# A change to a kernel

A Trainium2 kernel in raw Bass. Each change is traced through the code before it is run; then its result is given, and at the end why.

## The inputs

From the reference program:

~~~python
kernel_name = 'mk_flamingo_gated_d2_seqx_r8_8a06e5'
~~~

The reference program's inputs, by name, type and shape:

~~~text
x: float32 [2, 512, 128]
ctx_1024: float32 [2, 77, 128]
g_xattn: float32 [2]
g_ffn: float32 [2]
L0_xattn_Wq: float32 [128, 128]
L0_xattn_bq: float32 [128]
L0_xattn_Wk: float32 [128, 128]
L0_xattn_bk: float32 [128]
L0_xattn_Wv: float32 [128, 128]
L0_xattn_bv: float32 [128]
L0_xattn_Wp: float32 [128, 128]
L0_xattn_bp: float32 [128]
L0_ffn_W1: float32 [8, 128, 512]
L0_ffn_b1: float32 [8, 512]
L0_ffn_W2: float32 [8, 512, 128]
L0_ffn_b2: float32 [8, 128]
L0_ffn_Wr: float32 [128, 8]
L0_ffn_br: float32 [8]
L1_xattn_Wq: float32 [128, 128]
L1_xattn_bq: float32 [128]
L1_xattn_Wk: float32 [128, 128]
L1_xattn_bk: float32 [128]
L1_xattn_Wv: float32 [128, 128]
L1_xattn_bv: float32 [128]
L1_xattn_Wo: float32 [128, 128]
L1_xattn_bo: float32 [128]
L1_ffn_ln_w: float32 [128]
L1_ffn_ln_b: float32 [128]
L1_ffn_router_w: float32 [128, 8]
L1_ffn_gate_w: float32 [8, 128, 256]
L1_ffn_up_w: float32 [8, 128, 256]
L1_ffn_down_w: float32 [8, 256, 128]
L1_ffn_sh_gate: float32 [128, 256]
L1_ffn_sh_up: float32 [128, 256]
L1_ffn_sh_down: float32 [256, 128]
~~~

## The kernel

This version passes the check below. Parts that the changes do not touch are left out, as marked.

~~~python
from contextlib import ExitStack
import numpy as np
import concourse.bass as bass
from concourse import mybir
ALU = mybir.AluOpType
ACT = mybir.ActivationFunctionType
AX = mybir.AxisListType
F32 = mybir.dt.float32
F32R = mybir.dt.float32r
P = 128
B, T, C, S = 2, 512, 128, 77
H, D = 16, 8
TB = T // P
NTILE = B * TB
NE, HID = 8, 512
CH0 = HID // P
INTER = 256
# ... lines 18 to 29 left out
for _name, _w in (("ident", P), ("ones", P), ("heads", P), ("hmask", H), ("rank", NE), ("power", TB),
# ... lines 31 to 34 left out
EARLY, KEPT = AT["pick"], AT["spread"]
B1 = NE * CH0
# ... lines 37 to 43 stand in the diff
             if CLASS_AT[c] + j * KEYS[c] < (k + 1) * P and CLASS_AT[c] + (j + 1) * KEYS[c] > k * P]
    return slots[0], slots[-1] + 1
def constants():
    a = np.zeros((P, NCONST), np.float32)
    p = np.arange(P)
    a[p, AT["ident"] + p] = 1
    a[:, AT["ones"]:AT["ones"] + P] = 1
    a[:, AT["heads"]:AT["heads"] + P] = p[:, None] // D == p[None, :] // D
    for c in range(NC):
        for j in range(SLOTS):
            h, i = c + NC * j, c * SLOTS + j
            a[:, AT["hmask"] + i] = p // D == h
            for n in range(KEYS[c]):
                q = CLASS_AT[c] + j * KEYS[c] + n
                a[n * STRIDE[c], AT["pick"] + q] = 1
                at = AT["vmask"] + q // P * VW + i * (D + 1)
                a[q % P, at:at + D + 1] = 1
    a[:, AT["rank"]:AT["rank"] + NE] = NE - np.arange(NE)
    a[:, AT["power"]:AT["power"] + TB] = -0.5
    for e in range(NE):
        for r in (e, NE + e):
# ... lines 65 to 87 stand in the diff
    n = u // CH1 + 2
    if u % CH1:
        return None
# ... lines 91 to 98 stand in the diff
        def sem(name):
            return stack.enter_context(nc.semaphore(name))
        bank = [stack.enter_context(nc.psum_tensor(f"bank{i}", [P, 512], F32)) for i in range(8)]
# ... lines 102 to 104 left out
        ident, headm, ones = K("ident", P), K("heads", P), K("ones", P)
        X = sb("X", [P, B, TB, C])
        ctx_sb = sb("ctx_sb", [S, B, C])
        accT = sb("accT", [P, B, T])
        wraw = accT[:, :, :].rearrange("p b (i c) -> p (b i) c", c=C)
# ... lines 110 to 123 stand in the diff
        veps = sb("veps", [P, TB])
        rstd = sb("rstd", [P, TB])
        xn = sb("xn", [P, TB, C])
        xnT = sb("xnT", [P, B, T])
# ... lines 128 to 157 left out
        wT = sb("wT", [2 * NE, B, T], F32R)
        spreadr = sb("spreadr", [2 * NE, NE * P], F32R)
        a_in = [sb(f"a_in{i}", [P, HID]) for i in range(NRAW)]
        b_in = [sb(f"b_in{i}", [P, CH0 * C]) for i in range(NRAW)]
        wa = [[sb(f"wa_{p}{i}", [P, HID], F32R) for p in ("hi", "lo")] for i in range(NE + 1)]
# ... lines 163 to 169 stand in the diff
        prodbuf = sb("prodbuf", [P, 2 * T])
        prod = [prodbuf[:, i * T:(i + 1) * T] for i in range(2)]
        spread_raw = prodbuf[0:2 * NE, :]
# ... lines 173 to 191 stand in the diff
        def wide(ap, n=D):
            return ap.unsqueeze(2).to_broadcast([ap.shape[0], ap.shape[1], n])
# ... lines 194 to 197 left out
        def steps(k, u, own):
            for name, step in own.items():
                if name in PACE[max(k, 1)] and (u is None or PACE[k][name] == u):
                    step(k)
# ... lines 202 to 211 stand in the diff
                    sp.dma_start(spread_raw, const[0:2 * NE, KEPT:]).then_inc(s["const3_in"], 16)
                if i >= NRAW:
                    p = i - NRAW
                    sp.wait_ge(s["conv0"] if p < NE else s["conv1"], p + 1 if p < NE else p - NE + 1)
                a, d, r = a_in[i % NRAW], b_in[i % NRAW], w_in[i % NRAW]
                if i < NE:
                    sp.dma_start(a[:, :], w1[i]).then_inc(r, 16)
# ... lines 219 to 230 stand in the diff
            sp.wait_ge(s["out_done"], 16 * B)
        @block.gpsimd
        def _(pool):
# ... lines 234 to 237 left out
            def rest0(e):
                pool.wait_ge(s["conv0_hi"], e + 1)
                a, d = a_in[e % NRAW], b_in[e % NRAW]
                pool.tensor_tensor(wa[e][1][:, :], a[:, :], wa[e][0][:, :].bitcast(F32), ALU.subtract)
                pool.tensor_tensor(wd[e][1][:, :], d[:, :], wd[e][0][:, :].bitcast(F32), ALU.subtract).then_inc(s["conv0"], 1)
            def split1(n):
                pool.wait_ge(w_in[(NE + n) % NRAW], loaded(NE + n))
                if n > 0:
                    pool.wait_ge(s["down_done"], U0 + CH0 * n)
                a, d, m = a_in[(NE + n) % NRAW], b_in[(NE + n) % NRAW], (n - 1) % (NE + 1)
                pool.tensor_copy(wa[m][0][:, :], a[:, :]).then_inc(s["conv1_hi"], 1)
                pool.tensor_copy(wd[m][0][:, 0:CH1 * C], d[:, 0:CH1 * C]).then_inc(s["conv1_hi"], 1)
                pool.wait_ge(s["conv1_hi"], 2 * n + 2)
                pool.tensor_tensor(wa[m][1][:, :], a[:, :], wa[m][0][:, :].bitcast(F32), ALU.subtract)
                pool.tensor_tensor(wd[m][1][:, 0:CH1 * C], d[:, 0:CH1 * C], wd[m][0][:, 0:CH1 * C].bitcast(F32),
                                   ALU.subtract).then_inc(s["conv1"], 1)
            def accumulate(j):
                b = j // NE
                pool.wait_ge(s["mult_done"], j + 1)
                pool.wait_ge(s["acc_init"], b + 1)
                if j > 0:
                    pool.wait_ge(s["accum_done"], j)
                pool.tensor_tensor(accT[:, b, :], accT[:, b, :], prod[j % 2][:, :], ALU.add).then_inc(s["accum_done"], 1)
            pool.wait_ge(s["const_in"], 16)
# ... lines 262 to 268 left out
            for j in range(2 * NE):
                accumulate(j)
                if j == 2:
                    power(3)
                if j == NE - 1:
                    power(4)
                    split1(0)
                if j == 2 * NE - 2:
                    power(5)
                if j >= NE:
                    split1(j - NE + 1)
            def low_x(w):
                pool.wait_ge(s["xwhi_done"], w + 1)
                pool.tensor_tensor(xwlo[w % 2][:, :], xw[w % 2][:, :], xwhi[w % 2][:, :].bitcast(F32), ALU.subtract)\
                    .then_inc(s["xwlo_done"], 1)
# ... lines 284 to 289 stand in the diff
                if v < U1:
                    steps(3, v, own)
        @block.tensor
        def _(pe):
# ... lines 294 to 302 left out
                return last
            pe.wait_ge(s["const_in"], 16)
# ... lines 305 to 316 stand in the diff
                turn4(ps, flat(xn[:, :, :])).then_inc(s["xnT_ps"], 1)
            def turn_x(k):
                turn_norm(2 * k, bank[4] if k < 2 else bank[7])
            def queries(k):
                pe.wait_ge(s["xnT_done"], 2 * k + 1)
                for t in range(TB):
                    o = bank[5][:, t * C:(t + 1) * C]
                    pe.matmul(o, xnT[:, k, t * P:(t + 1) * P], WT[:, 0, :], start=True, stop=False)
                    last = pe.matmul(o, ones[0:1, :], BQ0, start=False, stop=True)
                last.then_inc(s["q_ps"], 1)
            def turn_q(k):
# ... lines 328 to 330 left out
            def output(k):
# ... lines 332 to 335 left out
                for t in range(TB):
# ... lines 337 to 342 left out
                    last = pe.matmul(o, ones[0:1, :], BP0 if k < 2 else BO1, start=False, stop=True)
                last.then_inc(s["y_ps"], 1)
            def turn_r(k):
# ... lines 346 to 351 stand in the diff
                    if k < 2:
                        last = pe.matmul(o, ones[0:1, :], BR, start=False, stop=True)
                last.then_inc(s["lg_ps"], 1)
            def turn_w(k):
# ... lines 356 to 360 left out
            def b2_sum(k):
                pe.wait_ge(s["wT_done"], k + 1)
                pe.matmul(bank[4][:, :], b2x2[:, :], wT[:, k, :].bitcast(F32), start=True, stop=True).then_inc(s["b2_ps"], 1)
            def back(k):
                pe.wait_ge(s["accum_done"], NE * (k - 1))
                turn4(bank[6], accT[:, k % B, :]).then_inc(s["back_ps"], 1)
            def qt(k):
                pe.wait_ge(s["xnT_done"], 2 * k + 1)
                pe.matmul(bank[6][:, :], WT[:, 4, :], xnT[:, k % B, :], start=True, stop=True).then_inc(s["qt_ps"], 1)
            def scores(k, i):
                n = (k - 2) * TB + i
                a, c = pair(n)
# ... lines 373 to 382 stand in the diff
            def turn_p(k, i):
# ... lines 384 to 391 stand in the diff
                last.then_inc(s["pt_ps"], 1)
            def pv(k, i):
                n = (k - 2) * TB + i
                pe.wait_ge(s["pt_done"], n + 1)
                if n == 0:
                    pe.wait_ge(s["vb_done"], 1)
                for m in range(SCH):
                    w = min(P, SCORES - m * P)
                    lo, hi = heads_of(m)
                    last = pe.matmul(pair(n)[1][:, P + lo * (D + 1):P + hi * (D + 1)], PT[n % 2][0:w, m * P:(m + 1) * P],
                                     Vb[0:w, k % B, m, lo * (D + 1):hi * (D + 1)], start=m == 0, stop=m == SCH - 1,
                                     skip_group_check=True)
                last.then_inc(s["pv_ps"], 1)
            def turn_o(k):
# ... lines 406 to 417 stand in the diff
            pe.wait_ge(s["cx_done"], 3)
            queries(0)
            for m, bias in ((1, BK0), (2, BV0)):
                for b in range(B):
                    o = bank[3][0:S, ((m - 1) * B + b) * C:((m - 1) * B + b + 1) * C]
                    pe.matmul(o, ctxT[:, b * S:(b + 1) * S], WT[:, m, :], start=True, stop=False)
                    pe.matmul(o, ones[0:1, 0:S], bias, start=False, stop=True).then_inc(s["kv_ps"], 1)
# ... lines 425 to 443 left out
            pe.wait_ge(s["const2_in"], 16)
# ... lines 445 to 451 left out
            pe.wait_ge(s["spread_set"], 1)
            def up(u):
                b, e, c = u // U0, u // CH0 % NE, u % CH0
                if u < U0 and c == 0:
                    pe.wait_ge(s["conv0"], e + 1)
# ... lines 457 to 461 left out
                if u >= 2:
                    pe.wait_ge(s["gelu_done"], u - 1)
                mm3(bank[u % 2][:, :], [p[:, c * P:(c + 1) * P] for p in wa[e]], (xhi[:, b, :], xlo[:, b, :]),
                    True, True).then_inc(s["up_done"], 1)
            def spread(j):
                if j >= 2:
                    pe.wait_ge(s["mult_done"], j - 1)
                pe.wait_ge(s["wT_done"], j // NE + 1)
                pe.matmul(bank[2 + j % 2][:, :], spreadr[:, j % NE * P:(j % NE + 1) * P], wT[:, j // NE, :],
                          start=True, stop=True).then_inc(s["wb_ps"], 1)
            def down(u):
                j, c = u // CH0, u % CH0
                pe.wait_ge(s["lo_done"], u + 1)
                if c == 0:
                    pe.wait_ge(s["wb_done"], j + 1)
                mm3(bank[2 + j % 2][:, :], [p[:, c * C:(c + 1) * C] for p in wd[j % NE]],
                    (hhi[u % NH][:, :], hlo[u % NH][:, :]), c == 0, c == CH0 - 1).then_inc(s["down_done"], 1)
            up(0)
# ... lines 480 to 491 stand in the diff
                    pe.wait_ge(s["conv1"], n + 1)
                if n == 0:
                    pe.wait_ge(s["split_hi"], B + b + 1)
                    pe.wait_ge(s["split_lo"], B + b + 1)
                    xs = (xhi[:, b, :], xlo[:, b, :])
                else:
                    w = b * NE + n - 1
                    pe.wait_ge(s["xwlo_done"], w + 1)
                    xs = (xwhi[w % 2][:, :], xwlo[w % 2][:, :])
                if v >= 2:
                    pe.wait_ge(s["hm_done"], v - 1)
                for m in range(2):
                    ws = [p[:, m * INTER + c * P:m * INTER + (c + 1) * P] for p in wa[(n - 1) % (NE + 1)]]
                    last = mm3(bank[v % 2 * 2 + m][:, :], ws, xs, True, True)
                last.then_inc(s["gu_done"], 1)
            def spread1(w):
                if w > 0:
                    pe.wait_ge(s["xw_done"], w)
                pe.wait_ge(s["wT_done"], B + w // NE + 1)
                pe.matmul(bank[5][:, :], spreadr[:, w % NE * P:(w % NE + 1) * P], wT[:, w // NE, :],
# ... lines 512 to 518 stand in the diff
                    (hhi[v % NH][:, :], hlo[v % NH][:, :]), v % U1 == 0, v % U1 == U1 - 1).then_inc(s["dn_done"], 1)
            def final(b):
                pe.wait_ge(s["moe_done"], b + 1)
# ... lines 522 to 528 stand in the diff
            for v in range(2 * U1):
# ... lines 530 to 532 left out
                if v < U1:
# ... lines 534 to 560 stand in the diff
                act.copy(wd[e][0][:, :], b_in[e % NRAW][:, :]).then_inc(s["conv0_hi"], 1)
            def evac_x(k):
                act.wait_ge(s["xnT_ps"], 2 * k + 1)
                act.copy(xnT[:, k % B, :], (bank[4] if k < 2 else bank[7])[:, :]).then_inc(s["xnT_done"], 1)
            def q_exp(k):
                act.wait_ge(s["qsub_done"], k + 1)
                act.activation(qe[:, :], qe[:, :], ACT.Exp).then_inc(s["qexp_done"], 1)
            def evac_q(k):
                act.wait_ge(s["qT_ps"], k + 1)
                act.copy(q1T[:, :], bank[6][:, :]).then_inc(s["qT_done"], 1)
                act.copy(q2T[:, :], bank[7][:, :]).then_inc(s["qT_done"], 1)
            def evac_r(k):
                act.wait_ge(s["xnT_ps"], 2 * k + 2)
                affine = dict(scale=LNW, bias=LNB) if k >= 2 else {}
# ... lines 575 to 577 left out
            def r_exp(k):
# ... lines 579 to 583 left out
            def evac_w(k):
                act.wait_ge(s["wT_ps"], k + 1)
                act.copy(wT[:, k % B, :], bank[7 if k < 2 else 6][0:2 * NE, :]).then_inc(s["wT_done"], 1)
            def acc_init(k):
                act.wait_ge(s["b2_ps"], k + 1)
                act.copy(accT[:, k, :], bank[4][:, :]).then_inc(s["acc_init"], 1)
            def evac_qt(k):
                act.wait_ge(s["qt_ps"], k - 1)
                act.activation(QT[:, :], bank[6][:, :], ACT.Identity, bias=BQ1).then_inc(s["qt_done"], 1)
            def p_exp(k, g):
                g += (k - 2) * 2
                act.wait_ge(s["sub_done"], 2 * g + 2)
                d = sdbuf[g % 2][:, :]
                act.activation(d, d, ACT.Exp, scale=SCALE).then_inc(s["p_done"], 1)
            def evac_p(k, i):
                n = (k - 2) * TB + i
                a, c = pair(n)
                w = SCORES - 4 * P
                act.wait_ge(s["pt_ps"], n + 1)
                act.copy(PT[n % 2][:, 0:4 * P], a[:, :])
                act.copy(PT[n % 2][0:w, 4 * P:], c[0:w, 0:P]).then_inc(s["pt_done"], 1)
            def evac_o(k):
# ... lines 606 to 615 stand in the diff
            act.copy(vcols[:, :], bank[2][:, 160:160 + VECS]).then_inc(s["cx_done"], 1)
            act.activation(tg[:, :], bank[2][:, 224:228], ACT.Tanh).then_inc(s["cx_done"], 1)
            for i in range(2):
                act.wait_ge(s["wt_ps"], 4 * (i + 1))
                act.copy(flat(WT[:, 4 * i:4 * i + 4, :]), bank[i][:, :]).then_inc(s["wt_done"], 1)
            evac_x(0)
            act.wait_ge(s["kmax_done"], 1)
            act.copy(vs[:, :], bank[3][0:S, B * C:2 * B * C]).then_inc(s["v_done"], 1)
            q_exp(0)
            act.activation(kd[:, :, :], kd[:, :, :], ACT.Exp).then_inc(s["kexp_done"], 1)
            act.wait_ge(s["k1_ps"], 1)
            act.activation(KT[:, :], bank[2][:, 0:B * S], ACT.Identity, bias=BK1).then_inc(s["k1_done"], 1)
            act.copy(V1[:, :], bank[2][0:S, 160:160 + B * C]).then_inc(s["k1_done"], 1)
            high0(0)
            act.wait_ge(s["m2_ps"], B)
            act.copy(flat(M2[:, :, :]), bank[1][:, 0:B * C]).then_inc(s["m2_done"], 1)
# ... lines 632 to 634 left out
            act.wait_ge(s["const3_in"], 16)
            act.copy(spreadr[:, :], spread_raw).then_inc(s["spread_set"], 1)
# ... lines 637 to 639 left out
            r_exp(0)
            evac_w(0)
            acc_init(0)
            def spread_in(j):
                act.wait_ge(s["wb_ps"], j + 1)
                if j >= 2:
                    act.wait_ge(s["mult_done"], j - 1)
                act.copy(wb[j % 2][:, :], bank[2 + j % 2][:, :]).then_inc(s["wb_done"], 1)
            spread_in(0)
# ... lines 649 to 665 stand in the diff
                    act.wait_ge(s["gu_done"], used(w - 2))
                act.copy(xwhi[w % 2][:, :], xw[w % 2][:, :]).then_inc(s["xwhi_done"], 1)
            def silu(v):
                act.wait_ge(s["gu_done"], v + 1)
                if v >= 2:
                    act.wait_ge(s["hm_done"], v - 1)
                act.activation(sg[v % 2][:, :], bank[v % 2 * 2][:, :], ACT.Silu).then_inc(s["silu_done"], 1)
            def hm_hi(v):
# ... lines 674 to 680 stand in the diff
            silu(0)
            xw_hi(0)
# ... lines 683 to 691 stand in the diff
                if v < U1:
                    steps(3, v, own)
            moe(1)
        @block.vector
        def _(dve):
# ... lines 697 to 717 left out
            def residual(ps, b, gate):
                xb = flat(X[:, b, :, :])
                dve.scalar_tensor_tensor(xb, ps, tg[:, gate:gate + 1], xb, ALU.mult, ALU.add).then_inc(s["x_done"], 1)
# ... lines 721 to 725 left out
            def q_sub(k):
                dve.wait_ge(s["q_ps"], k + 1)
                head_softmax(grp(qe[:, :]), grp(bank[5][:, :]), qm[:, :]).then_inc(s["qsub_done"], 1)
            def q_norm(k):
# ... lines 730 to 736 left out
                for i, q in enumerate((q1, q2)):
                    dve.tensor_tensor(grp(q[:, :]), grp(qe[:, :]), wide(qs[:, i, :]), ALU.mult).then_inc(s["qsm_done"], 1)
            def resid(k):
# ... lines 740 to 742 left out
            def low(k):
# ... lines 744 to 746 left out
            def route(k):
# ... lines 748 to 756 left out
                else:
                    dve.tensor_reduce(rs[:, 0, :], lg[:, :, :], AX.X, ALU.max).then_inc(s["rsub_done"], 1)
# ... lines 759 to 764 left out
            def weights(k):
# ... lines 766 to 779 left out
            def resid_b(k):
# ... lines 781 to 785 left out
            def sub(k, i):
                n = (k - 2) * TB + i
                dve.wait_ge(s["sc_ps"], n + 1)
                src = [class_of(pair(n)[c > 0], c, CLASS_AT[c] - (FIRST if c else 0)) for c in range(NC)]
                for c in range(NC):
                    last = dve.tensor_reduce(smax[:, n, c * SLOTS:(c + 1) * SLOTS], src[c], AX.X, ALU.max)
                link(last)
                if n >= 4:
                    dve.wait_ge(s["pt_ps"], n - 3)
                for c in range(NC):
                    last = dve.tensor_tensor(class_of(sd[n // 2 % 2][:, n % 2, :], c, CLASS_AT[c]), src[c],
                                             wide(smax[:, n, c * SLOTS:(c + 1) * SLOTS], KEYS[c]), ALU.subtract)
                last.then_inc(s["sub_done"], 1)
            def att(k, i):
                n = (k - 2) * TB + i
                dve.wait_ge(s["pv_ps"], n + 1)
                o = pair(n)[1][:, P:P + VW].rearrange("p (c j v) -> p c j v", c=NC, v=D + 1)
                rec = orec[:, n, :].rearrange("p (c j) -> p c j", c=NC)
                link(dve.reciprocal(rec, o[:, :, :, D]))
# ... lines 805 to 815 stand in the diff
            normalise(0)
            q_sub(0)
            dve.wait_ge(s["kv_ps"], 2 * B)
            head_softmax(kd[:, :, :], grp(bank[3][0:S, 0:B * C]), km[:, :]).then_inc(s["kmax_done"], 1)
            dve.wait_ge(s["kexp_done"], 1)
            link(dve.tensor_reduce(km[:, :], kd[:, :, :], AX.X, ALU.add))
            link(dve.reciprocal(kr[:, :], km[:, :]))
            dve.tensor_tensor(grp(ks[:, :]), kd[:, :, :], wide(kr[:, :]), ALU.mult).then_inc(s["ksm_done"], 1)
            dve.wait_ge(s["kc_ps"], B)
            dve.tensor_copy(flat(kcum[:, :, :]), bank[0][:, 0:B * C]).then_inc(s["kvt_done"], 1)
            dve.tensor_tensor(KVT[:, :, :], grp(bank[0][:, B * C:2 * B * C], C),
                              headm.unsqueeze(1).to_broadcast([P, B, C]), ALU.mult).then_inc(s["kvt_done"], 1)
            dve.wait_ge(s["kvt_done"], 2)
            q_norm(0)
            dve.wait_ge(s["k1_done"], 2)
            for b in range(B):
                for c in range(NC):
                    n = KEYS[c]
                    key = KT[:, b * S:(b + 1) * S][:, 0:S:STRIDE[c]].unsqueeze(1).to_broadcast([P, SLOTS, n])
                    last = dve.tensor_tensor(class_of(Kb[:, b, :], c, CLASS_AT[c]), key,
                                             wide(K("hmask", H)[:, c * SLOTS:(c + 1) * SLOTS], n), ALU.mult)
            last.then_inc(s["kb_done"], 1)
            resid(0)
            normalise(1)
            layer_stats(1)
            mask = K("vmask", SCH * VW).rearrange("p (k v) -> p k v", k=SCH)
            dve.wait_ge(s["const2_in"], 16)
            for m in range(SCH):
# ... lines 844 to 858 left out
            weights(0)
            dve.wait_ge(s["xnT_ps"], 2)
            normalise(2)
            def weigh(j):
                dve.wait_ge(s["down_done"], CH0 * (j + 1))
                dve.wait_ge(s["wb_done"], j + 1)
                if j >= 2:
                    dve.wait_ge(s["accum_done"], j - 1)
                dve.tensor_tensor(prod[j % 2][:, :], bank[2 + j % 2][:, :], wb[j % 2][:, :], ALU.mult)\
# ... lines 868 to 880 stand in the diff
                    dve.wait_ge(s["gu_done"], used(w - 2))
                if w == 0:
                    dve.wait_ge(s["accum_done"], 2 * NE)
# ... lines 884 to 896 stand in the diff
                dve.tensor_tensor(z, bank[6 + b][:, :], flat(X[:, b, :, :]), ALU.add).then_inc(s["z_done"], 1)
                dve.wait_ge(s["z_done"], b + 1)
                residual(z, b, 3)
# ... lines 900 to 928 stand in the diff
    build(nc, *args, out)
    r = _run(nc, [arrays], core_ids=[0])
    return r.results[0]["out"]
~~~

## The check

Each version is built for the chip and then run in the instruction-level simulator with its race detector on. The run must end, and the outputs must be finite and agree with the reference within bounds. A version can fail by a data race, a semaphore race, a deadlock, NaN or inf, wrong values, a read of memory that it has not written, or a refusal by the build. The simulator fills memory that was never written with NaN and refuses most reads of bytes that still belong to an earlier tile.

## Change 1, to the kernel above

~~~diff
--- before.py
+++ after.py
@@ -37,7 +37,8 @@
 VECS = B1 + 4
 U0 = NE * CH0
 U1 = (NE + 1) * CH1
-NH = 3
+NHF = 2
+NH = 4
 NRAW = 3
 def heads_of(k):
     slots = [c * SLOTS + j for c in range(NC) for j in range(SLOTS)
@@ -65,23 +66,22 @@
             a[r, AT["spread"] + e * P:AT["spread"] + (e + 1) * P] = 1
     return a
 PACE = {
-    1: dict(turn_x=1, evac_x=2, queries=3, q_sub=4, q_exp=5, q_norm=7, turn_q=11, evac_q=12, output=13, resid=14,
-            power_r=14, norm_r=16, turn_r=17, evac_r=18, low=19, logits=19, route=20, r_exp=21, weights=22,
-            turn_w=24, evac_w=25, b2=26, acc_init=27),
-    2: dict(back=3, resid_b=4, power_x=4, norm_x=5, turn_x=6, evac_x=7, qt=8, evac_qt=9,
-            scores_0=10, scores_1=10, sub_0=11, sub_1=12, exp_0=13, turn_p0=14, evac_p0=15, pv_0=15, att_0=16,
-            turn_p1=16, evac_p1=16, pv_1=17, att_1=18,
-            scores_2=17, scores_3=18, sub_2=19, sub_3=20, exp_1=21, turn_p2=22, evac_p2=23, pv_2=23, att_2=24,
-            turn_p3=24, evac_p3=24, pv_3=25, att_3=26,
-            turn_o=26, evac_o=27, output=27, resid=28, power_r=28, norm_r=30, turn_r=30, evac_r=31, low=40, logits=40,
-            route=40, r_exp=40, weights=40, turn_w=40, evac_w=40),
-    3: dict(back=0, resid_b=0, power_x=0, norm_x=1, turn_x=2, evac_x=2, qt=2, evac_qt=3,
-            scores_0=3, sub_0=4, scores_1=4, sub_1=5, exp_0=5, turn_p0=6, evac_p0=6, pv_0=6, att_0=7,
-            turn_p1=7, evac_p1=7, pv_1=7, att_1=8,
-            scores_2=8, sub_2=8, scores_3=9, sub_3=9, exp_1=10, turn_p2=10, evac_p2=10, pv_2=11, att_2=11,
-            turn_p3=11, evac_p3=11, pv_3=12, att_3=12,
-            turn_o=13, evac_o=13, output=13, resid=13, power_r=13, norm_r=14, turn_r=14, evac_r=14, low=14,
-            logits=14, route=15, r_exp=15, weights=15, turn_w=15, evac_w=15),
+    1: dict(turn_x=1, evac_x=2, queries=3, q_sub=4, q_exp=5, q_norm=7, turn_q=10, evac_q=11, output=12, resid=13,
+            power_r=13, norm_r=15, turn_r=16, evac_r=17, low=18, logits=18, route=19, r_exp=20, weights=21,
+            turn_w=23, evac_w=24, b2=25, acc_init=26),
+    2: dict(back=3, resid_b=4, power_x=4, norm_x=6, turn_x=7, evac_x=8, qt=8, evac_qt=9,
+            scores_0=10, scores_1=10, sub_0=10, sub_1=11, scores_2=11, scores_3=12, sub_2=12, sub_3=13,
+            exp_0=13, exp_1=13, turn_p0=14, evac_p0=14, turn_p1=15, evac_p1=15, pv_0=15, att_0=16,
+            turn_p2=17, evac_p2=17, pv_1=16, att_1=17, turn_p3=18, evac_p3=18, pv_2=18, att_2=19, pv_3=19, att_3=20,
+            turn_o=21, evac_o=21, output=22, resid=23, power_r=23, norm_r=25, turn_r=26, evac_r=26, low=27, logits=27,
+            route=28, r_exp=28, weights=29, turn_w=30, evac_w=30),
+    3: dict(back=0, resid_b=0, power_x=0, norm_x=1, turn_x=2, evac_x=2, qt=3, evac_qt=3,
+            scores_0=4, sub_0=4, scores_1=4, sub_1=4, scores_2=5, sub_2=5, scores_3=5, sub_3=5,
+            exp_0=6, exp_1=6, turn_p0=6, evac_p0=6, pv_0=7, att_0=7,
+            turn_p1=7, evac_p1=7, pv_1=8, att_1=8, turn_p2=8, evac_p2=8, pv_2=9, att_2=9,
+            turn_p3=9, evac_p3=9, pv_3=10, att_3=10,
+            turn_o=11, evac_o=11, output=12, resid=12, power_r=12, norm_r=13, turn_r=13, evac_r=13, low=14,
+            logits=14, route=14, r_exp=15, weights=15, turn_w=15, evac_w=15),
 }
 def routed_at(v):
     b, u = v // U1, v % U1
@@ -91,8 +91,7 @@
     return b * NE + n - 1 if n <= NE else NE if (b == 0 and n == NE + 2) else None
 def used(w):
     return w // NE * U1 + CH1 * (w % NE + 2)
-def build(nc, const, x, ctx, gx, gf, wq0, bq0, wk0, bk0, wv0, bv0, wp0, bp0, w1, b1, w2, b2, wr, br,
-          wq1, bq1, wk1, bk1, wv1, bv1, wo1, bo1, lnw, lnb, rw, gw, uw, dw, shg, shu, shd, out):
+def build(nc, const, x, ctx, attn_w, cols, rows, router_w, b2_twice, w1, w2, gate_up_w, down_w, out):
     with ExitStack() as stack:
         def sb(name, shape, dt=F32):
             return stack.enter_context(nc.sbuf_tensor(name, shape, dt))
@@ -110,14 +109,13 @@
         WT = sb("WT", [P, 8, C])
         vrows = sb("vrows", [VECS, P])
         vcols = sb("vcols", [P, VECS])
-        brow = sb("brow", [1, 6 * C + NE])
-        grow = sb("grow", [1, 4])
+        brow = sb("brow", [1, 6 * C + NE + 4])
         tg = sb("tg", [P, 4])
         wr_sb = sb("wr_sb", [P, 2, NE])
         b2x2 = sb("b2x2", [2 * NE, C])
         ctxT = sb("ctxT", [P, B * S])
         BQ0, BK0, BV0, BP0, BV1, BO1 = [brow[0:1, i * C:(i + 1) * C] for i in range(6)]
-        BR = brow[0:1, 6 * C:6 * C + NE]
+        BR, gates = brow[0:1, 6 * C:6 * C + NE], brow[0:1, 6 * C + NE:]
         BQ1, BK1, LNW, LNB = [vcols[:, B1 + i:B1 + i + 1] for i in range(4)]
         stats = sb("stats", [P, TB, 6])
         mv = sb("mv", [P, TB, 2])
@@ -163,7 +161,7 @@
         wd = [[sb(f"wd_{p}{i}", [P, CH0 * C if i < NE else CH1 * C], F32R) for p in ("hi", "lo")] for i in range(NE + 1)]
         xhi = sb("xhi", [P, B, T], F32R)
         xlo = sb("xlo", [P, B, T], F32R)
-        hf = [sb(f"hf{i}", [P, T]) for i in range(NH)]
+        hf = [sb(f"hf{i}", [P, T]) for i in range(NHF)]
         hhi = [sb(f"hhi{i}", [P, T], F32R) for i in range(NH)]
         hlo = [sb(f"hlo{i}", [P, T], F32R) for i in range(NH)]
         wb = [sb(f"wb{i}", [P, T]) for i in range(2)]
@@ -173,19 +171,19 @@
         xw, sg = wb, prod
         xwhi = [sb(f"xwhi{i}", [P, T], F32R) for i in range(2)]
         xwlo = [sb(f"xwlo{i}", [P, T], F32R) for i in range(2)]
-        names = """const_in const2_in const3_in x_in ctx_in raw_in vec_in small_in spread_set
+        names = """const_in const2_in const3_in x_in ctx_in raw_in vec_in row_in small_in spread_set
             wt_ps wt_done cx_ps cx_done kv_ps kmax_done kexp_done ksm_done v_done kc_ps kvt_done m2_ps m2_done
             k1_ps k1_done kb_done vsel_ps vb_done
             veps_done rstd_done xn_done xnT_ps xnT_done q_ps qsub_done qexp_done mchain qsm_done qT_ps qT_done y_ps x_done
             split_hi split_lo lg_ps rsub_done rexp_done wfirst w_done wT_ps wT_done b2_ps acc_init
-            conv0_hi conv0 up_done gelu_done lo_done down_done wb_ps wb_done mult_done accum_done
+            conv0_hi conv0 up_done gelu_done hi_done lo_done down_done wb_ps wb_done mult_done accum_done
             back_ps qt_ps qt_done sc_ps sub_done p_done pt_ps pt_done pv_ps o_done oT_ps oT_done chain pchain
-            conv1_hi conv1 gu_done silu_done hm_done hmhi_done hmlo_done dn_done wb1_ps xw_done xwhi_done xwlo_done
+            conv1_hi conv1 gu_done silu_done hm_done hmhi_done lo_even lo_odd dn_done wb1_ps xw_done xwhi_done xwlo_done
             moe_done fin_ps z_done out_done""".split()
         s = {n: sem(n) for n in names}
         w_in = [sem(f"w_in{i}") for i in range(NRAW)]
         def loaded(i):
-            return sum(16 * (2 if n < NE else 3) for n in range(i % NRAW, i + 1, NRAW))
+            return 32 * (i // NRAW + 1)
         block = stack.enter_context(nc.Block())
         def grp(ap, n=D):
             return ap.rearrange("p (g d) -> p g d", d=n)
@@ -202,10 +200,10 @@
         @block.sync
         def _(sp):
             sp.dma_start(cst[:, 0:EARLY], const[:, 0:EARLY]).then_inc(s["const_in"], 16)
-            for b in range(B):
-                sp.dma_start(X[:, b, :, :], x[b].rearrange("(p t) c -> p t c", t=TB)).then_inc(s["x_in"], 16)
-            for i, w in enumerate((wq0, wk0, wv0, wp0, wq1, wk1, wv1, wo1)):
-                sp.dma_start(wraw[:, i, :], w).then_inc(s["raw_in"], 16)
+            for i in range(2):
+                sp.dma_start(X[:, i, :, :], x[i].rearrange("(p t) c -> p t c", t=TB)).then_inc(s["x_in"], 16)
+                sp.dma_start(wraw[:, 4 * i:4 * i + 4, :], attn_w[4 * i:4 * i + 4].rearrange("w p c -> p w c"))\
+                  .then_inc(s["raw_in"], 16)
             for i in range(NE + NE + 1):
                 if i == 1:
                     sp.dma_start(cst[:, EARLY:], const[:, EARLY:KEPT]).then_inc(s["const2_in"], 16)
@@ -219,12 +217,9 @@
                     sp.dma_start(d[:, :].rearrange("p (k d) -> p k d", k=CH0),
                                  w2[i].rearrange("(k p) d -> p k d", p=P)).then_inc(r, 16)
                 else:
-                    n = i - NE
-                    g, u, o = (shg, shu, shd) if n == 0 else (gw[n - 1], uw[n - 1], dw[n - 1])
-                    sp.dma_start(a[:, 0:INTER], g).then_inc(r, 16)
-                    sp.dma_start(a[:, INTER:], u).then_inc(r, 16)
+                    sp.dma_start(a[:, :], gate_up_w[i - NE]).then_inc(r, 16)
                     sp.dma_start(d[:, 0:CH1 * C].rearrange("p (k d) -> p k d", k=CH1),
-                                 o.rearrange("(k p) d -> p k d", p=P)).then_inc(r, 16)
+                                 down_w[i - NE].rearrange("(k p) d -> p k d", p=P)).then_inc(r, 16)
             for b in range(B):
                 sp.wait_ge(s["x_done"], 3 * B + b + 1)
                 sp.dma_start(out[b].rearrange("(p t) c -> p t c", t=TB), X[:, b, :, :]).then_inc(s["out_done"], 16)
@@ -284,6 +279,10 @@
             own = {"power_x": lambda k: power(2 * k), "power_r": lambda k: power(2 * k + 1)}
             low_x(0)
             for v in range(2 * U1):
+                if v % 2 == 0:
+                    pool.wait_ge(s["hmhi_done"], v + 1)
+                    pool.tensor_tensor(hlo[v % NH][:, :], hf[v % NHF][:, :], hhi[v % NH][:, :].bitcast(F32), ALU.subtract)\
+                        .then_inc(s["lo_even"], 1)
                 w = routed_at(v)
                 if w is not None:
                     low_x(w)
@@ -305,12 +304,13 @@
             pe.wait_ge(s["ctx_in"], 16)
             for b in range(B):
                 turn(bank[2][:, b * S:(b + 1) * S], ctx_sb[:, b, :], S).then_inc(s["cx_ps"], 1)
-            pe.wait_ge(s["vec_in"], 16 * 5)
+            pe.wait_ge(s["vec_in"], 16)
             turn(bank[2][:, 160:160 + VECS], vrows[:, :], VECS).then_inc(s["cx_ps"], 1)
-            pe.wait_ge(s["small_in"], 16 * 13)
-            pe.matmul(bank[2][:, 224:228], ones[0:1, :], grow[:, :], start=True, stop=True).then_inc(s["cx_ps"], 1)
-            pe.wait_ge(s["raw_in"], 16 * 8)
+            pe.wait_ge(s["row_in"], 16)
+            pe.matmul(bank[2][:, 224:228], ones[0:1, :], gates, start=True, stop=True).then_inc(s["cx_ps"], 1)
             for i in range(8):
+                if i % 4 == 0:
+                    pe.wait_ge(s["raw_in"], 16 * (i // 4 + 1))
                 turn(bank[i // 4][:, i % 4 * C:(i % 4 + 1) * C], wraw[:, i, :]).then_inc(s["wt_ps"], 1)
             def turn_norm(n, ps):
                 pe.wait_ge(s["xn_done"], n + 1)
@@ -346,6 +346,8 @@
                 turn_norm(2 * k + 1, bank[5] if k < 2 else bank[6])
             def logits(k):
                 pe.wait_ge(s["xnT_done"], 2 * k + 2)
+                if k == 0:
+                    pe.wait_ge(s["small_in"], 16 * 2)
                 for t in range(TB):
                     o = bank[6 if k < 2 else 7][:, t * NE:(t + 1) * NE]
                     last = pe.matmul(o, xnT[:, k % B, t * P:(t + 1) * P], wr_sb[:, k // 2, :], start=True, stop=k >= 2)
@@ -373,10 +375,8 @@
                 pe.wait_ge(s["qt_done"], k - 1)
                 if n == 0:
                     pe.wait_ge(s["kb_done"], 1)
-                if n in (2, 3):
-                    pe.wait_ge(s["o_done"], n - 1)
-                if n > TB:
-                    pe.wait_ge(s["sub_done" if n % 2 else "o_done"], n)
+                if i >= (2 if k == 2 else 1):
+                    pe.wait_ge(s["sub_done"], n - 1 if k == 2 else n)
                 q = QT[:, i * P:(i + 1) * P]
                 pe.matmul(a[:, 0:FIRST], q, Kb[:, k % B, 0:FIRST], start=True, stop=True)
                 pe.matmul(c[:, 0:SCORES - FIRST], q, Kb[:, k % B, FIRST:], start=True, stop=True).then_inc(s["sc_ps"], 1)
@@ -384,8 +384,9 @@
                 n = (k - 2) * TB + i
                 ps = pair(n)
                 pe.wait_ge(s["p_done"], n // 2 + 1)
-                if n >= TB and n % 2:
-                    pe.wait_ge(s["o_done"], n)
+                pe.wait_ge(s["sub_done"], TB * (k - 1))
+                if i >= (2 if k == 2 else 1):
+                    pe.wait_ge(s["o_done"], n - 1 if k == 2 else n)
                 for m in range(SCH):
                     w = min(P, SCORES - m * P)
                     last = turn(ps[m // 4][0:w, m % 4 * P:(m % 4 + 1) * P], sd[n // 2 % 2][:, n % 2, m * P:m * P + w])
@@ -406,12 +407,10 @@
                 pe.wait_ge(s["o_done"], TB * (k - 1))
                 turn4(bank[6], oo).then_inc(s["oT_ps"], 1)
             own = dict(back=back, turn_x=turn_x, queries=queries, turn_q=turn_q, qt=qt)
-            for g in range(2):
-                for i in (2 * g, 2 * g + 1):
-                    own[f"scores_{i}"] = lambda k, i=i: scores(k, i)
-                for i in (2 * g, 2 * g + 1):
-                    own[f"turn_p{i}"] = lambda k, i=i: turn_p(k, i)
-                    own[f"pv_{i}"] = lambda k, i=i: pv(k, i)
+            own.update({f"scores_{i}": lambda k, i=i: scores(k, i) for i in range(TB)})
+            for i in range(TB):
+                own[f"turn_p{i}"] = lambda k, i=i: turn_p(k, i)
+                own[f"pv_{i}"] = lambda k, i=i: pv(k, i)
             own.update(turn_o=turn_o, output=output, turn_r=turn_r, logits=logits, turn_w=turn_w, b2=b2_sum)
             turn_x(0)
             pe.wait_ge(s["wt_done"], 2)
@@ -480,12 +479,14 @@
             up(1)
             spread(0)
             for u in range(2 * U0):
-                if u % CH0 == 2 and u // CH0 + 1 < 2 * NE:
+                if u % CH0 == 3 and u // CH0 + 1 < 2 * NE:
                     spread(u // CH0 + 1)
                 steps(u // U0 + 1, u % U0, own)
                 if u + 2 < 2 * U0:
                     up(u + 2)
-                down(u)
+                if u >= 1:
+                    down(u - 1)
+            down(2 * U0 - 1)
             def gate_up(v):
                 b, n, c = v // U1, v // CH1 % (NE + 1), v % CH1
                 if b == 0 and c == 0:
@@ -512,7 +513,7 @@
                           start=True, stop=True).then_inc(s["wb1_ps"], 1)
             def down1(v):
                 b, n, c = v // U1, v // CH1 % (NE + 1), v % CH1
-                pe.wait_ge(s["hmlo_done"], v + 1)
+                pe.wait_ge(s["lo_odd" if v % 2 else "lo_even"], v // 2 + 1)
                 if v == U1:
                     pe.wait_ge(s["moe_done"], 1)
                 mm3(bank[4][:, :], [p[:, c * C:(c + 1) * C] for p in wd[(n - 1) % (NE + 1)]],
@@ -522,7 +523,6 @@
                 if b == 0:
                     pe.wait_ge(s["wT_done"], 2 * B)
                 turn4(bank[6 + b], accT[:, b, :]).then_inc(s["fin_ps"], 1)
-            steps(2, 40, own)
             gate_up(0)
             gate_up(1)
             spread1(0)
@@ -534,27 +534,19 @@
                     steps(3, v, own)
                 if v + 2 < 2 * U1:
                     gate_up(v + 2)
-                down1(v)
-                if v == U1 + 1:
+                if v >= 1:
+                    down1(v - 1)
+                if v == U1 + 2:
                     final(0)
+            down1(2 * U1 - 1)
             final(1)
         @block.scalar
         def _(act):
-            def row(v):
-                return v.rearrange("(a n) -> a n", a=1)
             act.dma_start(ctx_sb[:, :, :], ctx.rearrange("b s c -> s b c")).then_inc(s["ctx_in"], 16)
-            act.dma_start(vrows[0:B1, :], b1.rearrange("e (k p) -> (e k) p", p=P)).then_inc(s["vec_in"], 16)
-            for i, v in enumerate((bq1, bk1, lnw, lnb)):
-                act.dma_start(vrows[B1 + i:B1 + i + 1, :], row(v)).then_inc(s["vec_in"], 16)
-            for i, v in enumerate((bq0, bk0, bv0, bp0, bv1, bo1)):
-                act.dma_start(brow[0:1, i * C:(i + 1) * C], row(v)).then_inc(s["small_in"], 16)
-            act.dma_start(BR, row(br)).then_inc(s["small_in"], 16)
-            act.dma_start(grow[0:1, 0:2], row(gx)).then_inc(s["small_in"], 16)
-            act.dma_start(grow[0:1, 2:4], row(gf)).then_inc(s["small_in"], 16)
-            act.dma_start(wr_sb[:, 0, :], wr).then_inc(s["small_in"], 16)
-            act.dma_start(wr_sb[:, 1, :], rw).then_inc(s["small_in"], 16)
-            for i in range(2):
-                act.dma_start(b2x2[i * NE:(i + 1) * NE, :], b2).then_inc(s["small_in"], 16)
+            act.dma_start(vrows[:, :], cols).then_inc(s["vec_in"], 16)
+            act.dma_start(brow[:, :], rows).then_inc(s["row_in"], 16)
+            act.dma_start(wr_sb[:, :, :], router_w.rearrange("p (l e) -> p l e", l=2)).then_inc(s["small_in"], 16)
+            act.dma_start(b2x2[:, :], b2_twice).then_inc(s["small_in"], 16)
             def high0(e):
                 act.wait_ge(w_in[e % NRAW], loaded(e))
                 act.copy(wa[e][0][:, :], a_in[e % NRAW][:, :])
@@ -606,10 +598,8 @@
                 act.wait_ge(s["oT_ps"], k - 1)
                 act.copy(oT[:, :], bank[6][:, :]).then_inc(s["oT_done"], 1)
             own = dict(evac_x=evac_x, q_exp=q_exp, evac_q=evac_q, evac_qt=evac_qt)
-            for g in range(2):
-                own[f"exp_{g}"] = lambda k, g=g: p_exp(k, g)
-                for i in (2 * g, 2 * g + 1):
-                    own[f"evac_p{i}"] = lambda k, i=i: evac_p(k, i)
+            own.update({f"exp_{g}": lambda k, g=g: p_exp(k, g) for g in range(2)})
+            own.update({f"evac_p{i}": lambda k, i=i: evac_p(k, i) for i in range(TB)})
             own.update(evac_o=evac_o, evac_r=evac_r, r_exp=r_exp, evac_w=evac_w, acc_init=acc_init)
             act.wait_ge(s["cx_ps"], 4)
             act.copy(ctxT[:, :], bank[2][:, 0:B * S]).then_inc(s["cx_done"], 1)
@@ -649,17 +639,19 @@
             for u in range(2 * U0):
                 e, c = u // CH0 % NE, u % CH0
                 act.wait_ge(s["up_done"], u + 1)
-                if u >= NH:
-                    act.wait_ge(s["down_done"], u - NH + 1)
                 bias = vcols[:, e * CH0 + c:e * CH0 + c + 1]
-                act.activation(hhi[u % NH][:, :], bank[u % 2][:, :], ACT.Gelu, bias=bias)
-                act.activation(hf[u % NH][:, :], bank[u % 2][:, :], ACT.Gelu, bias=bias).then_inc(s["gelu_done"], 1)
-                if u % CH0 == 2 and u // CH0 + 1 < 2 * NE:
+                if u % 2 == 0:
+                    if u >= NH:
+                        act.wait_ge(s["down_done"], u - NH + 1)
+                    act.activation(hhi[u % NH][:, :], bank[u % 2][:, :], ACT.Gelu, bias=bias)
+                if u >= NHF:
+                    act.wait_ge(s["lo_done"], u - NHF + 1)
+                act.activation(hf[u % NHF][:, :], bank[u % 2][:, :], ACT.Gelu, bias=bias).then_inc(s["gelu_done"], 1)
+                if u % CH0 == 3 and u // CH0 + 1 < 2 * NE:
                     spread_in(u // CH0 + 1)
                 if u in (1, 4, 7):
                     high0(5 + u // 3)
                 steps(u // U0 + 1, u % U0, own)
-            steps(2, 40, own)
             def xw_hi(w):
                 act.wait_ge(s["xw_done"], w + 1)
                 if w >= 2:
@@ -674,7 +666,7 @@
                 act.wait_ge(s["hm_done"], v + 1)
                 if v >= NH:
                     act.wait_ge(s["dn_done"], v - NH + 1)
-                act.copy(hhi[v % NH][:, :], hf[v % NH][:, :]).then_inc(s["hmhi_done"], 1)
+                act.copy(hhi[v % NH][:, :], hf[v % NHF][:, :]).then_inc(s["hmhi_done"], 1)
             def moe(b):
                 act.wait_ge(s["dn_done"], U1 * (b + 1))
                 act.copy(accT[:, b, :], bank[4][:, :]).then_inc(s["moe_done"], 1)
@@ -683,9 +675,9 @@
             for v in range(2 * U1):
                 if v + 1 < 2 * U1:
                     silu(v + 1)
+                hm_hi(v)
                 if v == U1:
                     moe(0)
-                hm_hi(v)
                 w = routed_at(v)
                 if w is not None:
                     xw_hi(w)
@@ -805,11 +797,8 @@
                 dve.tensor_tensor(oo[:, i * C:(i + 1) * C].rearrange("p (j c d) -> p c j d", c=NC, d=D), o[:, :, :, 0:D],
                                   rec.unsqueeze(3).to_broadcast([P, NC, SLOTS, D]), ALU.mult).then_inc(s["o_done"], 1)
             own = dict(resid_b=resid_b, norm_x=lambda k: normalise(2 * k), q_sub=q_sub, q_norm=q_norm)
-            for g in range(2):
-                for i in (2 * g, 2 * g + 1):
-                    own[f"sub_{i}"] = lambda k, i=i: sub(k, i)
-                for i in (2 * g, 2 * g + 1):
-                    own[f"att_{i}"] = lambda k, i=i: att(k, i)
+            own.update({f"sub_{i}": lambda k, i=i: sub(k, i) for i in range(TB)})
+            own.update({f"att_{i}": lambda k, i=i: att(k, i) for i in range(TB)})
             own.update(resid=resid, norm_r=lambda k: normalise(2 * k + 1), low=low, route=route, weights=weights)
             dve.wait_ge(s["x_in"], 16 * B)
             layer_stats(0)
@@ -868,13 +857,17 @@
                    .then_inc(s["mult_done"], 1)
             for u in range(2 * U0):
                 dve.wait_ge(s["gelu_done"], u + 1)
-                dve.tensor_tensor(hlo[u % NH][:, :], hf[u % NH][:, :], hhi[u % NH][:, :].bitcast(F32), ALU.subtract)\
+                if u % 2:
+                    if u >= NH:
+                        dve.wait_ge(s["down_done"], u - NH + 1)
+                    dve.tensor_copy(hhi[u % NH][:, :], hf[u % NHF][:, :]).then_inc(s["hi_done"], 1)
+                    dve.wait_ge(s["hi_done"], u // 2 + 1)
+                dve.tensor_tensor(hlo[u % NH][:, :], hf[u % NHF][:, :], hhi[u % NH][:, :].bitcast(F32), ALU.subtract)\
                    .then_inc(s["lo_done"], 1)
-                if u % CH0 == 1 and u >= CH0:
+                if u % CH0 == 2 and u >= CH0:
                     weigh(u // CH0 - 1)
                 steps(u // U0 + 1, u % U0, own)
             weigh(2 * NE - 1)
-            steps(2, 40, own)
             def xw_make(w):
                 dve.wait_ge(s["wb1_ps"], w + 1)
                 if w >= 2:
@@ -884,13 +877,15 @@
                 dve.tensor_tensor(xw[w % 2][:, :], bank[5][:, :], xnT[:, w // NE, :], ALU.mult).then_inc(s["xw_done"], 1)
             def hm(v):
                 dve.wait_ge(s["silu_done"], v + 1)
-                if v >= NH:
-                    dve.wait_ge(s["dn_done"], v - NH + 1)
-                dve.tensor_tensor(hf[v % NH][:, :], bank[v % 2 * 2 + 1][:, :], sg[v % 2][:, :], ALU.mult).then_inc(s["hm_done"], 1)
+                if v >= NHF:
+                    dve.wait_ge(s["hmhi_done"], v - NHF + 1)
+                if v >= NHF and v % 2 == 0:
+                    dve.wait_ge(s["lo_even"], v // 2)
+                dve.tensor_tensor(hf[v % NHF][:, :], bank[v % 2 * 2 + 1][:, :], sg[v % 2][:, :], ALU.mult).then_inc(s["hm_done"], 1)
             def hm_lo(v):
                 dve.wait_ge(s["hmhi_done"], v + 1)
-                dve.tensor_tensor(hlo[v % NH][:, :], hf[v % NH][:, :], hhi[v % NH][:, :].bitcast(F32), ALU.subtract)\
-                   .then_inc(s["hmlo_done"], 1)
+                dve.tensor_tensor(hlo[v % NH][:, :], hf[v % NHF][:, :], hhi[v % NH][:, :].bitcast(F32), ALU.subtract)\
+                   .then_inc(s["lo_odd"], 1)
             def finish(b):
                 dve.wait_ge(s["fin_ps"], b + 1)
                 z = flat(xn[:, :, :])
@@ -900,29 +895,46 @@
             hm(0)
             xw_make(0)
             for v in range(2 * U1):
+                if v + 1 < 2 * U1:
+                    hm(v + 1)
                 w = routed_at(v)
                 if w is not None:
                     xw_make(w)
-                if v + 1 < 2 * U1:
-                    hm(v + 1)
-                hm_lo(v)
+                if v % 2:
+                    hm_lo(v)
                 if v < U1:
                     steps(3, v, own)
-                if v == U1 + 1:
+                if v == U1 + 2:
                     finish(0)
             finish(1)
-_INS = ['x', 'ctx_1024', 'g_xattn', 'g_ffn', 'L0_xattn_Wq', 'L0_xattn_bq', 'L0_xattn_Wk', 'L0_xattn_bk', 'L0_xattn_Wv',
-        'L0_xattn_bv', 'L0_xattn_Wp', 'L0_xattn_bp', 'L0_ffn_W1', 'L0_ffn_b1', 'L0_ffn_W2', 'L0_ffn_b2', 'L0_ffn_Wr',
-        'L0_ffn_br', 'L1_xattn_Wq', 'L1_xattn_bq', 'L1_xattn_Wk', 'L1_xattn_bk', 'L1_xattn_Wv', 'L1_xattn_bv',
-        'L1_xattn_Wo', 'L1_xattn_bo', 'L1_ffn_ln_w', 'L1_ffn_ln_b', 'L1_ffn_router_w', 'L1_ffn_gate_w', 'L1_ffn_up_w',
-        'L1_ffn_down_w', 'L1_ffn_sh_gate', 'L1_ffn_sh_up', 'L1_ffn_sh_down']
 def kernel(**inputs):
     import concourse.bacc as _bacc
     from concourse.bass_utils import run_bass_kernel_spmd as _run
+    def a0(name):
+        return np.asarray(inputs["L0_" + name])
+    def a1(name):
+        return np.asarray(inputs["L1_" + name])
+    arrays = dict(
+        in_const=constants(),
+        in_x=np.asarray(inputs["x"]),
+        in_ctx=np.asarray(inputs["ctx_1024"]),
+        in_attn_w=np.stack([a0("xattn_Wq"), a0("xattn_Wk"), a0("xattn_Wv"), a0("xattn_Wp"),
+                            a1("xattn_Wq"), a1("xattn_Wk"), a1("xattn_Wv"), a1("xattn_Wo")]),
+        in_cols=np.concatenate([a0("ffn_b1").reshape(B1, P), np.stack([a1("xattn_bq"), a1("xattn_bk"),
+                                                                       a1("ffn_ln_w"), a1("ffn_ln_b")])]),
+        in_rows=np.concatenate([a0("xattn_bq"), a0("xattn_bk"), a0("xattn_bv"), a0("xattn_bp"), a1("xattn_bv"),
+                                a1("xattn_bo"), a0("ffn_br"), np.asarray(inputs["g_xattn"]),
+                                np.asarray(inputs["g_ffn"])]).reshape(1, -1),
+        in_router_w=np.concatenate([a0("ffn_Wr"), a1("ffn_router_w")], axis=1),
+        in_b2_twice=np.concatenate([a0("ffn_b2"), a0("ffn_b2")]),
+        in_w1=a0("ffn_W1"),
+        in_w2=a0("ffn_W2"),
+        in_gate_up_w=np.concatenate([np.concatenate([a1("ffn_sh_gate")[None], a1("ffn_gate_w")]),
+                                     np.concatenate([a1("ffn_sh_up")[None], a1("ffn_up_w")])], axis=2),
+        in_down_w=np.concatenate([a1("ffn_sh_down")[None], a1("ffn_down_w")]),
+    )
+    arrays = {name: np.ascontiguousarray(a) for name, a in arrays.items()}
     nc = _bacc.Bacc("TRN2", target_bir_lowering=False, num_devices=1)
-    arrays = {"in_const": constants()}
-    for name in _INS:
-        arrays[f"in_{name}"] = np.ascontiguousarray(inputs[name])
     args = [nc.dram_tensor(name, a.shape, mybir.dt.from_np(a.dtype), kind="ExternalInput").ap()
             for name, a in arrays.items()]
     out = nc.dram_tensor("out", (B, T, C), F32, kind="ExternalOutput").ap()
~~~

### Trace

1. The hunks in diff order:
   - Constants: `NHF = 2`, `NH = 4`, so `hf` has 2 slots while `hhi`/`hlo` have 4.
   - `PACE`: every step is moved. Phase 2 loses its entries at 40, and `norm_r` goes from 30 to 25.
   - Arguments are packed: `attn_w, cols, rows, router_w, b2_twice, gate_up_w, down_w`. `brow` grows by 4 and `gates` replaces `grow`.
   - Semaphores `row_in`, `hi_done`, `lo_even`, `lo_odd` are new, and `loaded` is simplified.
   - SP: x and raw loads interleave, and each expert makes two DMAs.
   - Pool: even `hlo` in layer 1.
   - PE: waits on `raw_in`, `small_in`, `sub_done`, `o_done`; `spread` moves to `u % CH0 == 3`; `down`/`down1` run one trip late; `steps(2, 40)` is removed; `final(0)` moves.
   - ACT: fewer DMAs; even `hhi` only; the hf write waits on `lo_done`; `moe(0)` follows `hm_hi`.
   - DVE: odd `hhi` copy; `weigh` at `u % CH0 == 2`; hm order and waits; `finish(0)` at U1 + 2.
   - Host arrays are stacked.

2. Packing. `rows` holds 6*128 + 8 + 2 + 2 = 780 values and `brow` is 6*C+NE+4 = 780. `cols` is 32 + 4 rows = VECS. `gate_up_w[i]` is [128, 512], matching `a`. `router_w` is [128, 16], viewed as l=2. Order agrees with the BQ0..BO1, BR, gates slices. `cx_ps` still reaches 2+1+1 = 4. Shapes and contents hold.

3. `loaded(i)` is 32*(i//3+1): i=0 gives 32, i=3 gives 64, i=16 gives 192. Slot 1 has six loads (1,4,...,16) of two DMAs, 192. It agrees.

4. Do the small operands land before use? `brow` is covered by `row_in` >= 16 ahead of the gates matmul. `wr_sb` and `b2x2` are covered by `small_in` >= 32 in `logits(0)`, ahead of `b2_sum` on the same queue. Yes.

5. Does `pe.wait_ge(s["raw_in"], 16 * (i // 4 + 1))` name one DMA? At i=0 it waits for 16 while both raw loads may be in flight, each adding 16. The Trainium skill's DMA page says that with two DMAs on one semaphore the later one's early completions can fill the count. The earlier code waited for the full 16*8. This is a possible semaphore race; whether the simulator's detector treats same-queue loads as ordered is not shown. Open, and carried forward.

6. Layer-0 ring. ACT at even u writes `hhi[u % 4]` after `down_done` u-3. PE runs `down(u-4)` in trip u-3, and `up(u)` was issued in trip u-2. At u=4 it needs `down_done` 1, from trip 1. For odd u, DVE waits the same count, copies, increments `hi_done` to u//2+1 and waits for it. `hf[u % 2]` waits `lo_done` u-1, which is lo(u-2). This closes without a cycle.

7. `spread(2)` at u=7 needs `mult_done` 1. DVE `weigh(0)` runs at u=6 and needs `down_done` 4, given by `down(3)` in trip 4. `spread_in(2)` follows gelu 7 and precedes `down(8)` in trip 9. Good. In general DVE issues `weigh(j)` at u = 4(j+1)+2: weigh(2) at 14, weigh(7) at 34, weigh(14) at 62, weigh(15) after the loop.

8. Which Pool steps hang on those? The Pool loop is untouched: `accumulate(j)`, then `if j == 2: power(3)`, `if j == NE - 1: power(4)`, `if j == 2 * NE - 2: power(5)`. `accumulate(j)` first waits `mult_done` j+1. So power(3) needs weigh(2), power(4) needs weigh(7), power(5) needs weigh(14).

9. Compare with DVE's consumers.
   - `norm_r` of phase 1 is `normalise(3)` at u=15; weigh(2) is at 14. Fine.
   - `norm_x` of phase 2 is `normalise(4)` at u=32+6=38; weigh(7) is at 34. Fine.
   - `norm_r` of phase 2 is `normalise(5)` at local 25, u=57; weigh(14) is at 62. This is the wrong way round.
   - Before the change `norm_r=30` meant u=62, while weigh(14) stood at `u % CH0 == 1`, u=61, so it came first.

10. Does another issuer supply power(5)? Pool's `own` with `power_x` and `power_r` is stepped only by `steps(3, v, own)` in the later loop, giving power(6) and power(7). `power_r=23` in phase 2 has no caller on Pool, since the phase-2 powers are hand-placed in the accumulate loop. The body of `normalise` is left out. Its input `rstd` is Pool's product and `rstd_done` is the semaphore named for it; the passing kernel must order the two through it, or the race detector would object.

11. The cycle: DVE at u=57 waits for power(5). Pool must first pass `accumulate(13)` and `accumulate(14)`, needing `mult_done` 14 and 15. weigh(13) is at u=58 and weigh(14) at u=62, both behind `normalise(5)` on DVE's queue. Pool therefore stops at `accumulate(13)`. The skill's PSUM page gives VectorE and GpSimd queues as strict FIFO, so nothing passes the blocked instruction. Every schedule reaches this point.

12. Layer 1, briefly. `hm(v)` at even v waits `lo_even` v//2, which is Pool's lo(v-2); odd slots are read by DVE itself. `hm_hi` waits `dn_done` v-3 before rewriting `hhi`, and both lo writers follow `hmhi_done`. `hm(0)` follows weigh(15), which needs `down_done` 64, so the layer-0 reads of `hhi`/`hlo` are past. `down1(v)` waits v//2+1 of its parity: 1, 1, 2, 2. Nothing is wrong here.

13. Weighing. Two candidates stand. The `raw_in` wait is early but depends on how the detector treats two loads of one queue. The `normalise(5)`/power(5) cycle is fixed by program order and happens on any schedule. The forecast is a run that stops with DVE at u=57 and Pool at `accumulate(13)`, with a semaphore race on `raw_in` as the alternative.

Verdict before the run: it deadlocks (chance of passing: 4 in 100).

### Result

The version failed with a semaphore race.

~~~text
SemaphoreRace: PE (I-359) waits for semaphore $105 raw_in >= 16, which can be met by SP (I-54) (incremented it to 16) and also by SP (I-56) (incremented it to 32): on hardware the wait may pass after either.
~~~

## Trying a fix

Step 5: PE (I-359) needs `raw_in` >= 16, which SP's I-54 or I-56 can supply; each load needs its own semaphore. Steps 8 to 11: `power(5)` must precede `accumulate(13)`. Removing `steps(2, 40, own)` also lets `gate_up(1)` overwrite bank 3 before `weigh(15)`, and `silu(0)` `prod[0]` before `accumulate(14)`.

~~~diff
--- before.py
+++ after.py
@@ -172,5 +172,5 @@
         xwhi = [sb(f"xwhi{i}", [P, T], F32R) for i in range(2)]
         xwlo = [sb(f"xwlo{i}", [P, T], F32R) for i in range(2)]
-        names = """const_in const2_in const3_in x_in ctx_in raw_in vec_in row_in small_in spread_set
+        names = """const_in const2_in const3_in x_in ctx_in raw_in raw2_in vec_in row_in small_in spread_set
             wt_ps wt_done cx_ps cx_done kv_ps kmax_done kexp_done ksm_done v_done kc_ps kvt_done m2_ps m2_done
             k1_ps k1_done kb_done vsel_ps vb_done
@@ -204,5 +204,5 @@
                 sp.dma_start(X[:, i, :, :], x[i].rearrange("(p t) c -> p t c", t=TB)).then_inc(s["x_in"], 16)
                 sp.dma_start(wraw[:, 4 * i:4 * i + 4, :], attn_w[4 * i:4 * i + 4].rearrange("w p c -> p w c"))\
-                  .then_inc(s["raw_in"], 16)
+                  .then_inc(s["raw2_in" if i else "raw_in"], 16)
             for i in range(NE + NE + 1):
                 if i == 1:
@@ -269,5 +269,5 @@
                     power(4)
                     split1(0)
-                if j == 2 * NE - 2:
+                if j == 2 * NE - 4:
                     power(5)
                 if j >= NE:
@@ -311,5 +311,5 @@
             for i in range(8):
                 if i % 4 == 0:
-                    pe.wait_ge(s["raw_in"], 16 * (i // 4 + 1))
+                    pe.wait_ge(s["raw2_in" if i else "raw_in"], 16)
                 turn(bank[i // 4][:, i % 4 * C:(i % 4 + 1) * C], wraw[:, i, :]).then_inc(s["wt_ps"], 1)
             def turn_norm(n, ps):
@@ -524,4 +524,5 @@
                     pe.wait_ge(s["wT_done"], 2 * B)
                 turn4(bank[6 + b], accT[:, b, :]).then_inc(s["fin_ps"], 1)
+            pe.wait_ge(s["accum_done"], 2 * NE)
             gate_up(0)
             gate_up(1)
~~~

Each raw wait now has one possible source. `power(5)` follows `accumulate(12)`: `weigh(12)` stands at u=54, `resid(2)` at 55, `normalise(5)` at 57 and `weigh(13)` at 58, so the cycle opens. Waiting for `accum_done` 16 before `gate_up(0)` covers bank 3 and `prod[0]`; its producers need only issued down products, so no new cycle is visible. The remaining risk is a buffer or bank order in left-out lines that the earlier pace guaranteed. Chance of passing: 77 in 100.

The patched version failed with a data race.

~~~text
RaceCondition: Single-core race (core 0)
WRITE(hf1) without proper synchronization with prior op READ(hf1) which is DVE instruction #333, but this WRITE is only synchronized with DVE instructions through #331.
Prior Instruction I-3156 : DVE TensorTensor wait:S[hmhi_done]>=2 out=[dt.float32r@hlo1_set:[[512, 128], [1, 512]]] in=[dt.float32@hf1_set:[[512, 128], [1, 512]], dt.float32@hhi1_set:[[512, 128], [1, 512]]] op=AluOpType.subtract  update:S[lo_odd]++1
Current Instruction I-3164 : DVE TensorTensor wait:S[hmhi_done]>=2 out=[dt.float32@hf1_set:[[512, 128], [1, 512]]] in=[dt.float32@bank3_set:[[512, 128], [1, 512]], dt.float32@prodbuf_set+512:[[1024, 128], [1, 512]]] op=AluOpType.mult  update:S[hm_done]++1
~~~

### A second try, on top of the first

The first faults are gone; the first patch fell short by missing one they hid. I-3156 is `hm_lo(1)`: it reads `hf1` and increments `lo_odd`. I-3164 is `hm(3)`, which rewrites `hf1`; its printed wait `hmhi_done` >= 2 proves only that `hm_hi(1)` has read the slot, and the detector knows DVE only through #331, not #333. With `NHF = 2` the slot returns after two units, and `hm` guards only even v, by `lo_even` >= v // 2. Queue order on DVE is not completion, so odd v needs the same guard on `lo_odd`: the read in `hm_lo(v-2)` makes it (v-2) // 2 + 1 = v // 2. A wait in `hm` covers every later odd unit; layer 0 already has `lo_done` for this.

~~~diff
--- before.py
+++ after.py
@@ -881,6 +881,6 @@
                 if v >= NHF:
                     dve.wait_ge(s["hmhi_done"], v - NHF + 1)
-                if v >= NHF and v % 2 == 0:
-                    dve.wait_ge(s["lo_even"], v // 2)
+                if v >= NHF:
+                    dve.wait_ge(s["lo_odd" if v % 2 else "lo_even"], v // 2)
                 dve.tensor_tensor(hf[v % NHF][:, :], bank[v % 2 * 2 + 1][:, :], sg[v % 2][:, :], ALU.mult).then_inc(s["hm_done"], 1)
             def hm_lo(v):
~~~

`hm(3)` now waits for `lo_odd` >= 1, which `hm_lo(1)` supplies. `hm_lo(v-2)` always stands in DVE trip v-2 and `hm(v)` in trip v-1, so the wait follows its producer and closes no cycle. `lo_odd` is incremented only by one engine's compute instructions, `hm_lo` on DVE, so the count is unambiguous. The run reached layer 1 unit 3; what remains untested is phase 3 of the pace, `final(0)` and `finish(0)`, where the printed waits agree but some bodies are left out. Chance of passing: 83 in 100.

The patched version passed the check.

The pass confirms the separate raw semaphores and the `lo_odd` guard; it does not prove each hunk, and the patched version was not run on a chip. The last patch cures its fault. `accum_done` 16 before `gate_up(0)` orders more than needed: `silu(0)` needs 15, `gate_up(1)` `mult_done` 16; overlap with `accumulate(15)` is given up. For `prod[0]` the first try names the wrong edit: in change 1 `power(5)` still stood after `accumulate(14)`, and `gate_up(0)` waits, through the split and `normalise(5)`, for `power(5)`. As far as the left-out bodies of `power` and `normalise` can be inferred, the try's own move of `power(5)` to `accumulate(12)` takes that order away, and its `accum_done` wait restores it. "left-out lines": the fault stood in printed `hm`. "untested is phase 3": DVE had passed its trips 0 and 1.

## Why change 1 failed

The Trainium skill's DMA page gives the first rule: 16 engines finish independently, so DMAs in flight on one semaphore can fill a partial count. The old wait for 16*8 was full. The second rule, from the run: queue order on DVE did not satisfy the detector when `hf` was rewritten.

On a chip the results could be wrong. PE could transpose `wraw` parts that have not arrived and put wrong attention weights in `WT`. No run shows this.

The trace in hindsight. Step 5 found the exact line but left it open, on how the detector treats same-queue loads. The skill page denies completion order even on one queue, so the line was not safe to leave open. Step 13 then ranked it below the cycle, though PE meets this wait in its preamble, long before DVE's u=57.

The cycle of steps 8 to 11 recounts correctly, resting on the left-out bodies of `power` and `normalise`, but no run showed it: the semaphore race came first, and the first try moved `power(5)` along with its other edits.

Step 12's "Nothing is wrong here" is false. Its "odd slots are read by DVE itself" took queue order for enough, and the first try's run refuted that for `hf1`. It also did not watch `sg`, which is `prod`, or banks 2 and 3. No step listed the order lost with `steps(2, 40, own)`, which followed `weigh(2 * NE - 1)` on DVE. In the printed lines nothing else ordered `gate_up(1)` after `weigh(15)`; the patched version adds an `accum_done` wait. No run shows this fault by itself.

Step 1's "every step is moved" is also false: phase 1 keeps `turn_x=1` to `q_norm=7`, and phase 2 keeps `back=3`. Nothing in the verdict rests on it.

To carry over. When several DMAs without an order between them increment one semaphore, check that each wait asks for the full total, or that every increment it leaves out is ordered after the wait or after the increments it counts; splitting a full wait into a partial one without such an order is a race even on one queue. When a block of late steps is removed, list the buffers and banks whose reuse it had ordered. When a ring gets fewer slots, find for each rewrite a wait that orders it, directly or through other waits, after every reader, those on the writer's own engine included.
